# A change to a kernel

A Trainium2 kernel in raw Bass. Each change is traced through the code before it is run; then its result is given, and at the end why.

## The inputs

From the reference program:

~~~python
kernel_name = 'mk_xattn_ffn_d1_seqx_r2_b27d78'
~~~

The reference program's inputs, by name, type and shape:

~~~text
x: float32 [8, 512, 1024]
ctx_2048: float32 [8, 512, 1024]
itok_BxS_0_1023: int32 [8, 512]
L0_xattn_W_kvc: float32 [1024, 256]
L0_xattn_W_dq: float32 [1024, 384]
L0_xattn_W_uq: float32 [384, 2048]
L0_xattn_W_qr: float32 [384, 1024]
L0_xattn_W_uk: float32 [256, 2048]
L0_xattn_W_kr: float32 [256, 64]
L0_xattn_W_uv: float32 [256, 2048]
L0_xattn_W_o: float32 [2048, 1024]
L0_ffn_ln_gamma: float32 [1024]
L0_ffn_ln_beta: float32 [1024]
L0_ffn_spline_bases: float32 [64, 16, 16]
L0_ffn_spline_slopes: float32 [64, 16, 16]
L0_ffn_output_scale: float32 [64]
~~~

## The kernel

This version passes the check below. Parts that the changes do not touch are left out, as marked.

~~~python
from contextlib import ExitStack
import concourse.bass as bass
from concourse import mybir
F32 = mybir.dt.float32
F32R = mybir.dt.float32r
BF16 = mybir.dt.bfloat16
I32 = mybir.dt.int32
U32 = mybir.dt.uint32
ALU = mybir.AluOpType
ACT = mybir.ActivationFunctionType
AX = mybir.AxisListType
P = 128
# ... lines 13 to 19 left out
SLICE = 16
NT = 64
CLUSTERS = 8
def xattn_ffn_kernel(nc, x, ctx_in, seg, w_kvc, w_dq, w_uq, w_qr, w_uk, w_kr, w_uv, w_o,
# ... lines 24 to 29 left out
    TT = T // P
    DB = D // P
    CB, QB = KVC // P, QC // P
    HQ = 4
    NQ = H // HQ
    SCALE = 1.0 / float(P + R) ** 0.5
    NTOK = B * T // P
    assert T == HALF and HQ * HR == P and 2 * R == P and D == 2 * HALF and NT * SLICE == D
# ... lines 38 to 43 left out
    def pos_a(b, q, k):
        if isinstance(q, int) and q == 0 and k == 0:
            return b * AN + 2
        return b * AN + A0 + q * AQ + k
    def pos_b(b, q, k):
        if isinstance(q, int) and q == 0 and k == 0:
# ... lines 50 to 59 left out
    def rope_no(b, q):
        return b * (NQ + 1) + (0 if isinstance(q, int) and q == 0 else 1 + q)
    def rope_base(b, q):
        return b * NR + (0 if isinstance(q, int) and q == 0 else 1 + 4 * q)
    def tile_no(b, q, i, qt):
        return b * H * TT + (q * HQ + i) * TT + qt
    NF = 25
    NL = 5
    with ExitStack() as ctx:
# ... lines 69 to 86 left out
        PT = [sb("probsT_hi", [P, TT, T], F32R), sb("probsT_lo", [P, TT, T], F32R)]
# ... lines 88 to 134 left out
        xsl = sb("x_slice", [P, NTOK, SLICE])
# ... lines 136 to 197 left out
        s_turn, s_pthi, s_ptlo = sem("probs_turned"), sem("probsT_hi_done"), sem("probsT_lo_done")
# ... lines 199 to 203 left out
        s_f = sem("ffn_steps")
# ... lines 205 to 263 left out
        def _(sp):
            def load_dq(b):
                if not (isinstance(b, int) and b == 0):
                    wait_apart(sp, fullD, pos_av(b - 1, NQ - 1, HQ - 1) + 1)
                sp.dma_start(wD[:, :, :], wdq_v).then_inc(s_wd[0], 16)
            def load_kvc(b):
                if isinstance(b, int) and b == 0:
# ... lines 271 to 275 left out
            def load_xs(b, j):
                if j >= 2:
                    wait_apart(sp, fullT, b * TN + 2 * (j - 2) + 2)
                elif isinstance(b, int) and b == 1:
                    for half in range(2):
                        wait_apart(sp, s_wo[half], 16 * PAIRS)
                elif not (isinstance(b, int) and b == 0):
                    wait_apart(sp, fullT, b * TN)
                src = x_t[b, j] if j < TT else c_t[b, j - TT]
                sp.dma_start(xs[:, j % 2, :], src).then_inc(s_xs[j % 2], 16)
            def head_no(b, q, i):
                return b * H + q * HQ + i
            def raw_uq(q, i, to):
                h, slot = q * HQ + i, i % 2
                sp.dma_start(to[:, slot], wuq_v[:, :, bass.ds(h * P, P)]).then_inc(s_uqr[slot], 16)
            def raw_uk(q, i, to):
                h, slot = q * HQ + i, i % 2
                sp.dma_start(to[:, slot], wuk_v[:, :, bass.ds(h * P, P)]).then_inc(s_ukr[slot], 16)
# ... lines 294 to 299 left out
            def put_uq(q, i, n):
                slot = i % 2
                wait_apart(sp, s_wuq[slot], 16 * n)
                sp.dma_start(flat(uq_dram[bass.ds(q * HQ + i, 1)]),
                             wuq[:, slot].rearrange("p s c n -> p (s c n)").bitcast(F32)).then_inc(s_uqs[slot], 16)
            def put_uk(q, i, n):
                slot = i % 2
                wait_apart(sp, s_wuk[slot], 16 * n)
                sp.dma_start(flat(uk_dram[bass.ds(q * HQ + i, 1)]),
                             wuk[:, slot].rearrange("p s c n -> p (s c n)").bitcast(F32)).then_inc(s_uks[slot], 16)
# ... lines 310 to 322 left out
            def raw_o(q, pair):
                n = q * 2 + pair
                if pair == 0 and isinstance(q, int):
# ... lines 326 to 333 left out
            def load_uq(b, q, i, at):
                quad, j = at
                slot = i % 2
                wait_apart(sp, fullA, pos_a(b, quad, 1 + j) + 1)
                sp.dma_start(wuq[:, slot].rearrange("p s c n -> p (s c n)").bitcast(F32),
                             flat(uq_dram[bass.ds(q * HQ + i, 1)])).then_inc(s_wuq[slot], 16)
            def load_uk(b, q, i, at):
                quad, j = at
                slot = i % 2
                wait_apart(sp, fullB, pos_b(b, quad, 1 + j) + 1)
                sp.dma_start(wuk[:, slot].rearrange("p s c n -> p (s c n)").bitcast(F32),
                             flat(uk_dram[bass.ds(q * HQ + i, 1)])).then_inc(s_wuk[slot], 16)
# ... lines 346 to 354 left out
            def load_o(b, q, pair, half):
                n = q * 2 + pair
                if isinstance(q, int) and q == 0 and pair == 0:
# ... lines 358 to 363 left out
            def stack_head(b, q, i):
                n = rope_no(b, q)
                if not (isinstance(b, int) and b == 0 and isinstance(q, int) and q == 0):
                    wait_apart(sp, s_S, tile_no(b, q, i, 0) - (HQ - 1) * TT)
                wait_apart(sp, s_rhi, n + 1)
                wait_apart(sp, s_rlo, n + 1)
                src = slice(i * HR, (i + 1) * HR)
                for lo, part in ((0, rh[:, :, :].bitcast(F32)), (R, rr[:, :, :])):
                    for j in range(2):
                        sp.dma_start(stack[lo + j * HR:lo + (j + 1) * HR, i, :].bitcast(F32),
                                     part[src, j, :]).then_inc(s_stack[i], 16)
            gamma_v = gamma.rearrange("(a n) -> a n", a=1).broadcast_to([P, D])
            def ffn_loads(b, q):
                if isinstance(q, int):
                    wait_apart(sp, fullA, b * AN + 4)
                    wait_apart(sp, fullB, b * BN + 3)
# ... lines 380 to 386 stand in the diff
                if isinstance(b, int) and b == 0:
                    for i in range(HQ):
                        stack_head(b, q, i)
                    return
                load_qr(b, q, nxt)
                stack_head(b, q, 0)
                ffn_loads(b, q)
                load_uq(b, q, 2, (q, 0))
                for i in range(1, HQ - 1):
                    stack_head(b, q, i)
                load_uk(b, q, 2, (q, 0))
                if not isinstance(q, int):
                    load_o(b, q - 1, 1, 0)
                stack_head(b, q, HQ - 1)
            def ffn_stores(b, q):
# ... lines 402 to 404 left out
                wait_apart(sp, s_f, k * NF + 17)
                sp.dma_start(flat(oh_dram[bass.ds(k, 1)]), oh[:, :]).then_inc(s_oh, 16)
            def heads(b, q, nxt, q0):
                load_uq(b, q, 3, (q, 1))
                load_uk(b, q, 3, (q, 1))
                if not q0:
# ... lines 411 to 426 left out
            def heads0(q, nxt, q0):
                n = 2 * q
                if not q0:
                    put_o(q - 1, 1, 0)
                split_after(q, 2, n + 2, (nxt, 0))
                if not q0:
# ... lines 433 to 443 left out
            load_xs(0, 0)
            load_xs(0, 1)
# ... lines 446 to 449 left out
            load_xs(0, 2)
            load_xs(0, 3)
# ... lines 452 to 456 left out
            load_xs(0, 4)
            load_xs(0, 5)
            load_kvc(0)
            load_xs(0, 6)
            load_xs(0, 7)
# ... lines 462 to 479 left out
            raw_uv(1, uv_raw)
            def body(b, first, last):
                if first:
                    heads0(0, 1, True)
                    with sp.Fori(1, NQ) as q:
                        into(b, q, (q + 1) % NQ)
                        split_after(q, 1, 2 * q + 1, (q, 3))
                        heads0(q, (q + 1) % NQ, False)
                    split_after(0, 1, 2 * NQ + 1, None)
                    put_o(NQ - 1, 1, 0)
                    put_o(NQ - 1, 1, 1)
# ... lines 491 to 504 stand in the diff
                    load_o(b, NQ - 1, 1, 1)
                if not last:
                    load_xs(b + 1, 2)
                    load_xs(b + 1, 3)
                    load_dq(b + 1)
                    load_xs(b + 1, 4)
                    load_xs(b + 1, 5)
                    load_kvc(b + 1)
                    load_kr(b + 1)
                    load_xs(b + 1, 6)
                    load_xs(b + 1, 7)
# ... lines 516 to 520 left out
                    if first:
                        for slot in range(2):
                            wait_apart(sp, s_uqs[slot], 16 * (H // 2 + 1))
                            wait_apart(sp, s_uks[slot], 16 * (H // 2 + 1))
                            wait_apart(sp, s_wos[slot], 16 * PAIRS)
# ... lines 526 to 548 left out
        def _(pool):
# ... lines 550 to 565 left out
            def masks(b, first):
                if not first:
                    wait_apart(pool, s_sm, b * H * TT)
                    wait_apart(pool, s_turn, b * H * TT)
                else:
                    for slot in range(2):
                        wait_apart(pool, s_wuq[slot], 16)
                        wait_apart(pool, s_wuk[slot], 16)
                pool.dma_start(segi[:, :], seg_v[b], allow_slow_non_contiguous=True).then_inc(s_seg, 16)
                wait_apart(pool, s_seg, 16 * (b + 1))
                c = Chain(pool, s_mask, b * NM)
                c.do(pool.iota(kidi, [[1, T]], base=0, channel_multiplier=0))
                c.do(pool.tensor_copy(kidx, kidi))
                c.do(pool.tensor_copy(segf[:, 0, :], segi[:, :]))
                c.do(pool.tensor_scalar(segf[:, 1, :], segf[:, 0, :], -float(LOOKBACK), None, ALU.add))
                for t in range(TT):
                    lo, hi = mtmp[:, 0, :], mtmp[:, 1, :]
                    c.do(pool.tensor_scalar(lo, kidx, segf[:, 1, t:t + 1], None, ALU.is_ge))
                    c.do(pool.tensor_scalar(hi, kidx, segf[:, 0, t:t + 1], None, ALU.is_le))
# ... lines 585 to 592 stand in the diff
                wait_apart(pool, s_rhi, rope_no(b, k) + 1)
                pool.tensor_tensor(rr[:, :, :], rr[:, :, :], rh[:, :, :].bitcast(F32), ALU.subtract)\
                    .then_inc(s_rlo, 1)
            def k_rope_lo(b):
                wait_apart(pool, s_rhi, b * (NQ + 1) + 2)
                pool.tensor_tensor(krl[:, :], rt[:, :], krh[:, :].bitcast(F32), ALU.subtract)\
                    .then_inc(s_rlo, 1)
            def wo_lo(q, pair, half):
                n = (q * 2 + pair) * 2 + half
                wait_apart(pool, s_woh, n + 1)
                pool.tensor_tensor(WO[:, half, 1], xs[:, :, half * HALF:(half + 1) * HALF],
                                   WO[:, half, 0].bitcast(F32), ALU.subtract).then_inc(s_wo[half], 16)
# ... lines 605 to 622 left out
            def ffn_rstds(b, t):
                base = (b * TT + t) * NF
                wait_apart(pool, s_f, base + 4)
                pool.tensor_tensor(mv2[:, 3:4], mv2[:, 2:3], nhalf[:, :], ALU.pow).then_inc(s_rstd2, 1)
                wait_apart(pool, s_f, base + 9)
                pool.tensor_tensor(mv2[:, 7:8], mv2[:, 6:7], nhalf[:, :], ALU.pow).then_inc(s_rstd2, 1)
            def ffn_sums(b, t, x1):
                k = b * TT + t
                wait_apart(pool, s_f, k * NF + 10)
                pool.tensor_tensor(fy, fy, x1, ALU.add).then_inc(s_fpool, 1)
                wait_apart(pool, s_sign, k + 1)
                pool.tensor_tensor(fs, fs, ssb[:, :], ALU.mult).then_inc(s_fpool, 1)
            def ffn_select(b, t):
                base = (b * TT + t) * NF
                wait_apart(pool, s_f, base + 17)
                pool.tensor_tensor(fs.rearrange("p (t j) -> p t j", j=SLICE),
# ... lines 639 to 645 stand in the diff
            pool.dma_start(ssf, ss_dram.rearrange("(a t) j -> a (t j)", a=1).broadcast_to([P, D]))\
                .then_inc(s_ssb, 16)
            wait_apart(pool, s_ssb, 16)
            setup(pool.tensor_copy(ssb[:, :], ssf))
            qr_lo(0, qr_raw0)
            for i in range(2):
                uq_lo(0, i, uq_raw0)
                uk_lo(0, i, uk_raw0)
            uv_lo(0, uv_raw0)
            masks(0, True)
            rope_lo(0, 0)
            k_rope_lo(0)
            def split_quad(q, q0):
                uq_lo(q, 2, uq_raw)
                uk_lo(q, 2, uk_raw)
                if not q0:
                    wo_lo(q - 1, 1, 1)
                qr_lo(q + 1, qr_raw)
                uq_lo(q, 3, uq_raw)
                uk_lo(q, 3, uk_raw)
                wo_lo(q, 0, 0)
                uq_lo(q + 1, 0, uq_raw)
                uk_lo(q + 1, 0, uk_raw)
# ... lines 669 to 682 stand in the diff
                        uq_lo(q, 1, uq_raw)
                        uk_lo(q, 1, uk_raw)
                        wo_lo(q - 1, 1, 0)
                        split_quad(q, False)
                    else:
                        ffn(q)
                if first:
                    uq_lo(NQ, 1, uq_raw)
                    uk_lo(NQ, 1, uk_raw)
# ... lines 692 to 698 stand in the diff
            batches(pool, body)
            for t in range(TT):
                ffn_rstds(B - 1, t)
                ffn_sums(B - 1, t, acc[:, t, :])
                ffn_select(B - 1, t)
            wait_apart(pool, fullD, B * DN)
            wait_apart(pool, fullC, B * CN)
            wait_apart(pool, fullA, B * AN)
            wait_apart(pool, fullB, B * BN)
            c = Chain(pool, s_iota, 0)
            c.do(pool.iota(rampi[:, 0:GRID], [[1, GRID]], base=0, channel_multiplier=0))
# ... lines 710 to 714 left out
            rows = out.rearrange("b s (t j) -> (b s t) j", j=SLICE)
            wait_apart(pool, s_z, 16 * NTOK)
            for k in range(NTOK):
                if k % 8 == 0:
                    wait_apart(pool, s_gv, NG0 + (k // 8 + 1) * NGG)
                pool.indirect_dma_start(rows, bass.IndirectOffsetOnAxis(ap=idxi[:, k:k + 1], axis=0),
# ... lines 721 to 723 left out
        def _(act):
            def stage_turned(b, j, ctx_side):
                for half in range(2):
                    k = (TT * 2 if ctx_side else 0) + 2 * j + half
                    act.wait_ge(fullT, b * TN + k + 1)
                    if k == 0 and not (isinstance(b, int) and b <= 1):
                        act.wait_ge(s_f, (b - 1) * TT * NF)
                        act.wait_ge(s_fpool, (b - 1) * TT * 3)
                        act.wait_ge(s_z, 16 * (b - 1) * TT)
                    if k == 0 and isinstance(b, int) and b == 0:
                        act.wait_ge(s_setup, 9)
                    if k == 0 and isinstance(b, int) and b == 1:
                        for slot in range(2):
                            act.wait_ge(s_wuq[slot], 16 * (H // 2 + 1))
                            act.wait_ge(s_wuk[slot], 16 * (H // 2 + 1))
# ... lines 739 to 750 left out
            def uq_hi(q, i, n, raw, at=None):
                slot = i % 2
                act.wait_ge(s_uqr[slot], 16 * n)
                if at is not None:
                    quad, j = at
                    act.wait_ge(fullA, pos_a(0, quad, 1 + j) + 1)
                    act.wait_ge(s_uqs[slot], 16 * (n - 1))
                act.activation(wuq[:, slot, 0], raw[:, slot], ACT.Copy).then_inc(s_uqh, 1)
            def uk_hi(q, i, n, raw, at=None):
                slot = i % 2
                act.wait_ge(s_ukr[slot], 16 * n)
                if at is not None:
                    quad, j = at
                    act.wait_ge(fullB, pos_b(0, quad, 1 + j) + 1)
                    act.wait_ge(s_uks[slot], 16 * (n - 1))
                act.activation(wuk[:, slot, 0], raw[:, slot], ACT.Copy).then_inc(s_ukh, 1)
# ... lines 767 to 786 left out
            def q_hi(b, q, i):
                act.wait_ge(fullA, pos_a(b, q, 1 + i) + 1)
                if not (isinstance(q, int) and q == 0 and i == 0):
# ... lines 790 to 794 left out
            def values(b, q, *kts):
                for kt in kts:
                    act.wait_ge(fullD, pos_v(b, q, kt) + 1)
                    act.activation(V[0][:, kt, :], psD[:, :], ACT.Copy).then_inc(s_vhi, 1)
# ... lines 799 to 816 left out
            def turned(b, q, i, qt):
                act.wait_ge(s_turn, tile_no(b, q, i, qt) + 1)
                act.activation(PT[0][:, :, qt * P:(qt + 1) * P],
                               psT[qt % 2][:, :].rearrange("p (c n) -> p c n", c=TT), ACT.Copy)\
                   .then_inc(s_pthi, 1)
            def attended(b, q, i):
                act.wait_ge(fullD, pos_av(b, q, i) + 1)
                act.activation(attn[0][:, i, :], psD[:, :], ACT.Copy).then_inc(s_ahi, 1)
            def wo_hi(q, pair, half):
# ... lines 826 to 828 left out
                if not (isinstance(q, int) and q == 0 and pair == 0):
# ... lines 830 to 833 left out
            def sign(b, t):
                act.wait_ge(s_f, (b * TT + t) * NF + 11)
                act.activation(fs, fx, ACT.Sign).then_inc(s_sign, 1)
            def prologue(b, first):
                for j in range(0 if first else 2, TT):
                    stage_turned(b, j, False)
                if first:
# ... lines 841 to 855 left out
                rope_hi(b, 0, not first)
# ... lines 857 to 862 left out
            def body(b, first, last):
                def head(q, i, q0, nxt=None):
                    head0 = q0 and i == 0
                    before = (q, i - 1) if i > 0 else (q - 1, HQ - 1)
                    ahead = (q, i + 2) if i < 2 else (q + 1, i - 2)
                    n_ahead = 2 * q + 2 if i < 2 else 2 * q + 3
                    if not head0:
                        normalise(b, *before, 3)
                        turned(b, *before, 2)
                    expo(b, q, i, 0)
                    if i == 1:
                        values(b, q, 2)
                    if nxt is not None:
                        rope_hi(b, nxt, True)
                    normalise(b, q, i, 0)
                    if not head0:
                        turned(b, *before, 3)
                    expo(b, q, i, 1)
                    if i == 1:
                        values(b, q, 3)
                    if first:
# ... lines 884 to 894 stand in the diff
                        uk_hi(*ahead, n_ahead, uk_raw, (q, i))
                        if i == 1:
                            qr_hi(q + 1, qr_raw, q)
                        if i == 2:
                            uv_hi(q + 1, uv_raw, q)
                    normalise(b, q, i, 2)
                    if i < HQ - 1:
                        q_hi(b, q, i + 1)
                        k_hi(b, q, i + 1)
                    elif nxt is not None:
                        q_hi(b, nxt, 0)
# ... lines 906 to 911 stand in the diff
                        if first and not q0:
                            wo_hi(q - 1, 1, 1)
                        values(b, q, 1)
                    if first and i == 1:
                        wo_hi(q, 0, 0)
                    if first and i == 2:
                        wo_hi(q, 0, 1)
                    if first and i == HQ - 1:
                        wo_hi(q, 1, 0)
                for i in range(HQ - 1):
                    head(0, i, True)
                with act.Fori(1, NQ) as q:
                    head(q - 1, HQ - 1, False, q)
                    for i in range(HQ - 1):
                        head(q, i, False)
                head(NQ - 1, HQ - 1, False)
                normalise(b, NQ - 1, HQ - 1, 3)
                turned(b, NQ - 1, HQ - 1, 2)
                turned(b, NQ - 1, HQ - 1, 3)
                if first:
                    wo_hi(NQ - 1, 1, 1)
                if not last:
                    stage_turned(b + 1, 0, False)
                    stage_turned(b + 1, 1, False)
                attended(b, NQ - 1, HQ - 1)
                if not last:
                    prologue(b + 1, False)
            batches(act, body)
            for t in range(TT):
                sign(B - 1, t)
# ... lines 942 to 947 left out
        def _(dve):
            def norm_stats(b, t):
                xt = xs[:, t % 2, :]
                dve.wait_ge(s_xs[t % 2], 16 * (b * TT + t // 2 + 1))
                if not (isinstance(b, int) and b == 0 and t == 0):
                    dve.wait_ge(s_ln, (b * TT + t) * NL)
                c = Chain(dve, s_ln, (b * TT + t) * NL)
                for h in range(2):
                    c.do(dve.bn_stats(st[:, h, :], xt[:, h * HALF:(h + 1) * HALF]), wait=h == 1)
                c.do(dve.bn_aggr(mv[:, 0:2], st[:, :, :].rearrange("p a s -> p (a s)")))
                c.do(dve.tensor_scalar(mv[:, 2:3], mv[:, 1:2], LN_EPS, None, ALU.add), wait=False)
            def norm_x(b, t):
                xt = xs[:, t % 2, :]
                dve.wait_ge(s_rstd, b * TT + t + 1)
                dve.tensor_scalar(xt, xt, mv[:, 0:1], mv[:, 3:4], ALU.subtract, ALU.mult).then_inc(s_ln, 1)
# ... lines 963 to 981 left out
            def rope_q(b, q):
                n = rope_no(b, q)
                c = Chain(dve, s_rope, rope_base(b, q))
                if not (isinstance(n, int) and n == 0):
# ... lines 986 to 991 left out
                if not (isinstance(n, int) and n == 0):
# ... lines 993 to 1016 left out
            def mask_scores(b, q, i, qt, head0, very_first=False):
                n = tile_no(b, q, i, qt)
                if head0 and qt == 0:
# ... lines 1020 to 1028 left out
            def turned_lo(b, q, i, qt):
                dve.wait_ge(s_pthi, tile_no(b, q, i, qt) + 1)
                hi = PT[0][:, :, qt * P:(qt + 1) * P]
                dve.tensor_tensor(PT[1][:, :, qt * P:(qt + 1) * P],
                                  psT[qt % 2][:, :].rearrange("p (c n) -> p c n", c=TT),
                                  hi.bitcast(F32), ALU.subtract).then_inc(s_ptlo, 1)
            def attended_lo(b, q, i):
                dve.wait_ge(s_ahi, b * H + q * HQ + i + 1)
                dve.tensor_tensor(attn[1][:, i, :], psD[:, :], attn[0][:, i, :].bitcast(F32), ALU.subtract)\
                   .then_inc(freeD, 1)
            def add_out(b, q, pair, w, first_add=False):
                half, t = w // TT, w % TT
                if first_add:
                    dve.wait_ge(s_acc, 16 * TT * (b + 1))
                dve.wait_ge(fullC, pos_o(b, q, pair, w) + 1)
                a = acc[:, t, half * HALF:(half + 1) * HALF]
                dve.tensor_tensor(a, a, psC[:, :], ALU.add).then_inc(freeC, 1)
# ... lines 1046 to 1050 left out
            def ffn_chunks(b, t, x1, tail):
                k = b * TT + t
                c = Chain(dve, s_f, k * NF)
                def stats_x():
                    if not tail:
# ... lines 1056 to 1061 left out
                def aggregate_x():
                    c.do(dve.bn_aggr(mv2[:, 0:2], st2[:, :, :].rearrange("p a s -> p (a s)")))
                    c.do(dve.tensor_scalar(mv2[:, 2:3], mv2[:, 1:2], LN_EPS, None, ALU.add), wait=False)
                def norm():
                    dve.wait_ge(s_rstd2, 2 * k + 1)
                    if not (isinstance(k, int) and k == 0):
                        dve.wait_ge(s_z, z_before(k))
                    c.do(dve.tensor_scalar(fy, x1, mv2[:, 0:1], mv2[:, 3:4], ALU.subtract, ALU.mult))
                def stats_norm():
                    for h in range(2):
                        c.do(dve.bn_stats(st2[:, h, :], fy[:, h * HALF:(h + 1) * HALF]), wait=h == 1)
                def aggregate_norm():
                    c.do(dve.bn_aggr(mv2[:, 4:6], st2[:, :, :].rearrange("p a s -> p (a s)")))
                    c.do(dve.tensor_scalar(mv2[:, 6:7], mv2[:, 5:6], LN_EPS, None, ALU.add), wait=False)
                def scale_in():
                    wait_apart(dve, s_gam, 16 * (k + 1) if not tail else 16 * ((B - 1) * TT + 1))
                    c.do(dve.scalar_tensor_tensor(out=fx, in0=fy, scalar=mv2[:, 4:5], in1=gb_end if tail else gb,
                                                  op0=ALU.subtract, op1=ALU.mult))
                def shift_in():
# ... lines 1081 to 1084 left out
                    assert c.n == 11
                def score_tiles():
                    dve.wait_ge(s_fpool, k * 3 + 2)
                    c.do(dve.tensor_reduce(ts[:, :], fs.rearrange("p (t j) -> p t j", j=SLICE), AX.X, ALU.add))
                def choose():
# ... lines 1090 to 1092 left out
                    c.do(dve.scalar_tensor_tensor(out=key[:, :].rearrange("p (c t) -> p c t", c=CLUSTERS),
                                                  in0=wide, scalar=4096.0,
                                                  in1=tie[:, :].rearrange("p (c t) -> p c t", c=CLUSTERS),
                                                  op0=ALU.mult, op1=ALU.add))
                    c.do(dve.scalar_tensor_tensor(out=key[:, :], in0=ts[:, :], scalar=float(NT // CLUSTERS),
                                                  in1=key[:, :], op0=ALU.mult, op1=ALU.add))
                    c.do(dve.tensor_reduce(kmax[:, :], key[:, :], AX.X, ALU.max))
                    if not (isinstance(k, int) and k == 0):
                        dve.wait_ge(s_oh, z_before(k))
                    c.do(dve.tensor_scalar(oh[:, :], key[:, :], kmax[:, 0:1], None, ALU.is_equal), wait=False)
                    assert c.n == 17
                def take_slice():
# ... lines 1105 to 1110 stand in the diff
                    c.do(dve.scalar_tensor_tensor(out=cand[:, 0, :], in0=oh[:, :], scalar=mm[:, 0:1],
                                                  in1=cand[:, 2, :], op0=ALU.mult, op1=ALU.add), wait=False)
                    c.do(dve.scalar_tensor_tensor(out=cand[:, 1, :], in0=oh[:, :], scalar=mm[:, 1:2],
                                                  in1=cand[:, 2, :], op0=ALU.mult, op1=ALU.subtract))
# ... lines 1115 to 1123 stand in the diff
                qc_lo(b, 0, psA, freeA)
                qc_lo(b, 1, psB, freeB)
                qc_lo(b, 2, psA, freeA)
            def prologue(b):
                rope_q(b, 0)
                kvc_lo(b, 0, psB, freeB)
                kvc_lo(b, 1, psA, freeA)
                rope_k(b)
                q_lo(b, 0, 0)
                k_lo(b, 0, 0)
            for t in range(TT):
                norm_stats(0, t)
                norm_x(0, t)
# ... lines 1137 to 1146 left out
            for w in range(2):
                dve.wait_ge(s_seta, 2 + w)
                dve.tensor_tensor(wkrs[:, w, 1], wkrr[:, w], wkrs[:, w, 0].bitcast(F32), ALU.subtract)\
                   .then_inc(s_wkrd, 8)
            dve.wait_ge(s_const, 32)
            dve.wait_ge(s_setup, 9)
            queries_down(0)
            prologue(0)
            def body(b, first, last):
                def head(q, i, q0, nxt=None, ffn=None):
                    head0 = q0 and i == 0
# ... lines 1158 to 1164 stand in the diff
                            add_out(b, q - 1, qt // 3, (5 + qt) % 8)
                        if i == 1 and not q0:
                            add_out(b, q - 1, 1, 1 + qt)
                        if i == 2 and qt == 3:
                            add_out(b, q, 0, 0, q0)
                        elif i == 2 and not q0:
                            add_out(b, q - 1, 1, 5 + qt)
                        if i == HQ - 1:
                            add_out(b, q, 0, 1 + qt)
                    def add_before():
                        if i == 0 and not q0:
                            add_out(b, q - 1, 0, 4)
                        if i == 1 and not q0:
                            add_out(b, q - 1, 1, 0)
                        if i == 2 and not q0:
                            add_out(b, q - 1, 1, 4)
                        if i == HQ - 1:
                            add_out(b, q, 0, 0, first_quad)
                    first_quad = isinstance(q, int) and q == 0
# ... lines 1184 to 1186 left out
                    mask_scores(b, q, i, 0, head0, vf)
                    if not head0:
                        turned_lo(b, *before, 2)
                    invert(b, q, i, 0)
                    if i == 1:
                        values_lo(b, q, 2)
                    piece(0)
                    add(0)
                    mask_scores(b, q, i, 1, head0, vf)
                    if not head0:
                        turned_lo(b, *before, 3)
                    invert(b, q, i, 1)
                    if i == 1:
                        values_lo(b, q, 3)
                    piece(1)
                    add(1)
# ... lines 1203 to 1209 stand in the diff
                        values_lo(b, 0, 0)
                    add(2)
                    mask_scores(b, q, i, 3, head0, vf)
                    if i < HQ - 1:
                        q_lo(b, q, i + 1)
                        k_lo(b, q, i + 1)
                    elif nxt is not None:
                        q_lo(b, nxt, 0)
# ... lines 1218 to 1223 stand in the diff
                    if i == 0:
                        values_lo(b, q, 1)
# ... lines 1226 to 1243 stand in the diff
                turned_lo(b, NQ - 1, HQ - 1, 3)
                add_out(b, NQ - 1, 0, 6)
                add_out(b, NQ - 1, 0, 7)
                if first:
                    for t in range(2):
                        norm_stats(b + 1, t)
                        norm_x(b + 1, t)
                attended_lo(b, NQ - 1, HQ - 1)
                for t in range(TT):
                    if t == TT - 1 and not last:
                        queries_down(b + 1)
                    add_end(b, t, 0)
                    if t < 2 and not last:
                        norm_stats(b + 1, t + 2)
                    add_end(b, t, 1)
                    if t < 2 and not last:
                        norm_x(b + 1, t + 2)
                    if last:
                        for step in ffn_chunks(b, t, acc[:, t, :], True):
                            for slot in step:
                                for part in slot:
                                    part()
                if not last:
# ... lines 1267 to 1279 left out
            c.do(dve.tensor_tensor(fu, xsl[:, :, :], per_tile(fin[:, :, 0]), ALU.subtract))
# ... lines 1281 to 1293 left out
            for m in range(4):
                rows = slice(m * 8, (m + 1) * 8)
                eq = eqb[:, (m % 2) * 2048:(m % 2 + 1) * 2048]
                cells = fg[:, rows, :].rearrange("p k (j a) -> p (k j) a", a=1)
# ... lines 1298 to 1320 left out
                c.do(dve.tensor_tensor(fd[:, rows], bs[:, m, :, 1, :], fl[:, rows], ALU.mult))
                c.do(dve.tensor_tensor(fd[:, rows], fd[:, rows], bs[:, m, :, 0, :], ALU.add))
                c.do(dve.tensor_tensor(fd[:, rows], fd[:, rows],
                                       fin[:, rows, 2].rearrange("p (k a) -> p k a", a=1)
                                       .broadcast_to([P, 8, SLICE]), ALU.mult), wait=False)
            assert c.n == NG, c.n
        @block.tensor
        def _(pe):
            def turn_stage(b, j, ctx_side):
                jj = j + (TT if ctx_side else 0)
                if ctx_side:
                    pe.wait_ge(s_xs[j % 2], 16 * (b * TT + 2 + j // 2 + 1))
                else:
                    pe.wait_ge(s_ln, (b * TT + j + 1) * NL)
                for half in range(2):
                    k = 2 * jj + half
                    if k >= 2:
                        pe.wait_ge(freeT, b * TN + k - 1)
                    elif not (isinstance(b, int) and b == 0):
                        pe.wait_ge(s_ptlo, b * H * TT - 1 + k)
                    for c in range(4):
                        blk = 4 * half + c
                        mm_ = pe.transpose(psT[k % 2][:, c * P:(c + 1) * P],
                                           xs[:, j % 2, blk * P:(blk + 1) * P], ident)
                    mm_.then_inc(fullT, 1)
            def wait_free(free, n):
                if not (isinstance(n, int) and n == 0):
# ... lines 1348 to 1390 left out
            def values(b, q, *kts):
                pe.wait_ge(s_wuv, 16 * (b * NQ + q + 1))
                for kt in kts:
                    wait_free(freeD, pos_v(b, q, kt))
                    for c in range(CB):
                        for a, s in ((0, 0), (0, 1), (1, 0)):
                            mm_ = pe.matmul(psD[:, :], kvc[a][:, c, kt * P:(kt + 1) * P], wuv[:, s, c, :],
                                            start=c + s + a == 0, stop=c == CB - 1 and a == 1)
                    mm_.then_inc(fullD, 1)
            def scores(b, q, i, qt, very_first):
                n = tile_no(b, q, i, qt)
                if qt == 0:
# ... lines 1403 to 1405 left out
                    if i == 0 and isinstance(q, int):
# ... lines 1407 to 1419 left out
            def turn_probs(b, q, i, qt):
                n = tile_no(b, q, i, qt)
                pe.wait_ge(s_prob, n + 1)
                if not (isinstance(n, int) and n < 2):
                    pe.wait_ge(s_ptlo, n - 1)
                for c in range(TT):
                    mm_ = pe.transpose(psT[qt % 2][:, c * P:(c + 1) * P], E[:, qt, c * P:(c + 1) * P], ident)
                mm_.then_inc(s_turn, 1)
            def attend(b, q, i):
                pe.wait_ge(s_ptlo, tile_no(b, q, i, TT - 1) + 1)
                pe.wait_ge(freeD, pos_av(b, q, i))
                for kt in range(TT):
                    for v, p in ((0, 0), (0, 1), (1, 0)):
                        mm_ = pe.matmul(psD[:, :], V[v][:, kt, i * P:(i + 1) * P], PT[p][:, kt, :],
                                        start=kt == 0 and v + p == 0, stop=kt == TT - 1 and v == 1)
                mm_.then_inc(fullD, 1)
# ... lines 1436 to 1441 left out
            def out_proj(b, q, pair, w):
                half, t = w // TT, w % TT
                if t == 0:
                    pe.wait_ge(s_wo[half], 16 * ((b * NQ + q) * 2 + pair + 1))
                if w == 0:
                    pe.wait_ge(freeD, pos_av(b, q, 2 * pair + 1) + 1)
                wait_free(freeC, pos_o(b, q, pair, w))
                project(psC, pair, half, t).then_inc(fullC, 1)
# ... lines 1450 to 1474 left out
            for j in range(TT):
                turn_stage(0, j, False)
            down_q(0)
            turn_stage(0, 0, True)
            turn_stage(0, 1, True)
            rope_queries(0, 0)
            turn_stage(0, 2, True)
            turn_stage(0, 3, True)
            down_kv(0)
            into_heads(0)
            def body(b, first, last):
                def head(q, i, q0, nxt=None):
                    head0 = q0 and i == 0
                    vf = first and head0
                    before = (q, i - 1) if i > 0 else (q - 1, HQ - 1)
                    def out(qt):
                        if i == 0 and not q0:
                            out_proj(b, q - 1, qt // 3, (5 + qt) % 8)
                        if i == 1 and not q0:
                            out_proj(b, q - 1, 1, 1 + qt)
                        if i == 2 and qt == 3:
                            out_proj(b, q, 0, 0)
                        elif i == 2 and not q0:
                            out_proj(b, q - 1, 1, 5 + qt)
                        if i == HQ - 1:
                            out_proj(b, q, 0, 1 + qt)
                    quad, j = (q, i + 1) if i < HQ - 1 else (nxt, 0)
                    scores(b, q, i, 0, vf)
                    if not head0:
                        turn_probs(b, *before, 2)
                    if i == 1:
                        values(b, q, 2)
                    out(0)
                    if quad is not None:
                        queries(b, quad, j)
                    scores(b, q, i, 1, vf)
                    if not head0:
                        turn_probs(b, *before, 3)
                    if i == 1:
                        values(b, q, 3)
                    out(1)
# ... lines 1516 to 1528 stand in the diff
                    out(3)
                    if i == 0:
                        values(b, q, 1)
                for i in range(HQ - 1):
                    head(0, i, True)
                with pe.Fori(1, NQ) as q:
                    rope_queries(b, q)
                    head(q - 1, HQ - 1, False, q)
                    for i in range(HQ - 1):
                        head(q, i, False)
                head(NQ - 1, HQ - 1, False)
# ... lines 1540 to 1551 stand in the diff
                    if t < TT - 1:
                        out_end(b, t, 0)
                        out_end(b, t, 1)
                if not last:
                    down_q(b + 1)
                    turn_stage(b + 1, 0, True)
                    turn_stage(b + 1, 1, True)
                out_end(b, TT - 1, 0)
                out_end(b, TT - 1, 1)
                if not last:
                    rope_queries(b + 1, 0)
                    turn_stage(b + 1, 2, True)
                    turn_stage(b + 1, 3, True)
# ... lines 1565 to 1567 left out
            pe.wait_ge(s_f, NTOK * NF)
# ... lines 1569 to 1598 left out
def wait_apart(eng, sem, n):
    eng.wait_ge(sem, n)
    if not isinstance(n, int):
        eng.sem_inc(WAITS_APART[0], 1)
# ... lines 1603 to 1606 left out
    def do(self, ins, wait=True):
# ... lines 1608 to 1615 left out
def _rotary_tables(length, half):
    import numpy as _np
    steps = _np.arange(half, dtype=_np.float32) / _np.float32(half)
    inv = (_np.float32(1.0) / _np.power(_np.float32(10000.0), steps)).astype(_np.float32)
# ... lines 1620 to 1622 left out
def kernel(**inputs):
# ... lines 1624 to 1631 left out
    for name, a in data:
        arrays[f"in_{name}_dram"] = a
        args.append(nc.dram_tensor(f"in_{name}_dram", a.shape, _mybir.dt.from_np(a.dtype), kind="ExternalInput").ap())
    for i, (shape, dtype) in enumerate(_OUTS):
        dt = _mybir.dt.from_np(_np.dtype(dtype))
        args.append(nc.dram_tensor(f"out_{i}_dram", shape, dt, kind="ExternalOutput").ap())
# ... lines 1638 to 1641 left out
~~~

## The check

Each version is built for the chip and then run in the instruction-level simulator with its race detector on. The run must end, and the outputs must be finite and agree with the reference within bounds. A version can fail by a data race, a semaphore race, a deadlock, NaN or inf, wrong values, a read of memory that it has not written, or a refusal by the build. The simulator fills memory that was never written with NaN and refuses most reads of bytes that still belong to an earlier tile.

## Change 1, to the kernel above

~~~diff
--- before.py
+++ after.py
@@ -380,7 +380,7 @@
                     wait_apart(sp, s_x1, 16 * TT * b)
                     sp.dma_start(fsel, o_t[b - 1, q]).then_inc(s_x1in, 16)
                 else:
-                    wait_apart(sp, s_f, ((b - 1) * TT + q) * NF)
+                    wait_apart(sp, s_f, ((b - 1) * TT + q) * NF - 7)
                     sp.dma_start(fsel, flat(o_t[b - 1, bass.ds(q, 1)])).then_inc(s_x1in, 16)
                 sp.dma_start(gb, gamma_v).then_inc(s_gam, 16)
             def into(b, q, nxt):
@@ -491,14 +491,14 @@
                     load_xs(1, 0)
                     load_xs(1, 1)
                 else:
+                    if not last:
+                        load_xs(b + 1, 0)
+                        load_xs(b + 1, 1)
                     heads(b, 0, 1, True)
                     with sp.Fori(1, NQ) as q:
                         into(b, q, (q + 1) % NQ)
                         heads(b, q, (q + 1) % NQ, False)
-                    if not last:
-                        load_xs(b + 1, 0)
-                        load_xs(b + 1, 1)
-                    else:
+                    if last:
                         wait_apart(sp, fullT, B * TN)
                         sp.dma_start(gb_end, gamma_v).then_inc(s_gam, 16)
                     load_o(b, NQ - 1, 1, 0)
@@ -585,8 +585,8 @@
                     c.do(pool.tensor_tensor(lo, lo, hi, ALU.mult))
                     c.do(pool.tensor_scalar(mask[:, t, :], lo, 1.0, -NEG, ALU.subtract, ALU.mult))
                 assert c.n == NM
-            def rstds(b):
-                for t in range(TT):
+            def rstds(b, tiles):
+                for t in tiles:
                     wait_apart(pool, s_ln, (b * TT + t) * NL + 4)
                     pool.tensor_tensor(mv[:, 3:4], mv[:, 2:3], nhalf[:, :], ALU.pow).then_inc(s_rstd, 1)
             def rope_lo(b, k):
@@ -639,7 +639,7 @@
                                    fx.rearrange("p (t j) -> p t j", j=SLICE),
                                    onehot_wide(), ALU.mult).then_inc(s_fpool, 1)
             pool.dma_start(sl[0:NT, :], slopes.rearrange("t j g -> t (j g)")).then_inc(s_sl, 16)
-            rstds(0)
+            rstds(0, range(TT))
             wait_apart(pool, s_seta, 1)
             pool.dma_start(ss_dram, sgn64[0:NT, :]).then_inc(s_ssd, 16)
             wait_apart(pool, s_ssd, 16)
@@ -669,14 +669,18 @@
                 uv_lo(q + 1, uv_raw)
                 wo_lo(q, 0, 1)
             def body(b, first, last):
-                def ffn(q):
+                def ffn(q, rows=False):
                     ffn_rstds(b - 1, q)
+                    if rows:
+                        rstds(b + 1, [0])
                     ffn_sums(b - 1, q, fsel)
                     ffn_select(b - 1, q)
+                    if rows:
+                        rstds(b + 1, [1])
                 if first:
                     split_quad(0, True)
                 else:
-                    ffn(0)
+                    ffn(0, not last)
                 with pool.Fori(1, NQ) as q:
                     rope_lo(b, q)
                     if first:
@@ -692,7 +696,7 @@
                     wo_lo(NQ - 1, 1, 0)
                     wo_lo(NQ - 1, 1, 1)
                 if not last:
-                    rstds(b + 1)
+                    rstds(b + 1, range(0 if first else 2, TT))
                     masks(b + 1, False)
                     rope_lo(b + 1, 0)
                     k_rope_lo(b + 1)
@@ -884,11 +888,10 @@
                         uq_hi(*ahead, n_ahead, uq_raw, (q, i))
                     normalise(b, q, i, 1)
                     expo(b, q, i, 2)
-                    if not head0:
+                    late = q0 and i == 1
+                    if not head0 and not late:
                         attended(b, *before)
                     turned(b, q, i, 0)
-                    if i == 1 and not first:
-                        sign(b - 1, q)
                     if head0:
                         values(b, 0, 0)
                     if first:
@@ -906,6 +909,10 @@
                         k_hi(b, nxt, 0)
                     turned(b, q, i, 1)
                     expo(b, q, i, 3)
+                    if i == 1 and not first:
+                        sign(b - 1, q)
+                    if late:
+                        attended(b, *before)
                     if i == 0:
                         if not q0:
                             values(b, q, 0)
@@ -1105,6 +1112,10 @@
                     xk = xsl[:, k, :]
                     wait_apart(dve, s_fpool, k * 3 + 3)
                     c.do(dve.tensor_reduce(xk, fs.rearrange("p (t j) -> p j t", j=SLICE), AX.X, ALU.add))
+                    assert c.n == NF - 7
+                def range_of_slice():
+                    xk = xsl[:, k, :]
+                    c.n = NF - 7
                     c.do(dve.tensor_reduce(mm[:, 0:1], xk, AX.X, ALU.min), wait=False)
                     c.do(dve.tensor_reduce(mm[:, 1:2], xk, AX.X, ALU.max), wait=False)
                     c.do(dve.tensor_scalar(cand[:, 2, :], oh[:, :], 1.0, -BIG, ALU.subtract, ALU.mult))
@@ -1115,9 +1126,13 @@
                     c.do(dve.tensor_tensor(run[:, 0, :], run[:, 0, :], cand[:, 0, :], ALU.min), wait=False)
                     c.do(dve.tensor_tensor(run[:, 1, :], run[:, 1, :], cand[:, 1, :], ALU.max))
                     assert c.n == NF
+                later = [[range_of_slice] if slot == 1 else [] for slot in range(4)]
+                if isinstance(t, int) and t == 0 and not tail:
+                    return [[[stats_x, aggregate_x], [], [norm], []], [[stats_norm, aggregate_norm], [scale_in], [shift_in], []],
+                            [[score_tiles], [choose], [], [take_slice]], later]
                 return [[[stats_x, aggregate_x], [norm], [stats_norm, aggregate_norm], []],
                         [[], [scale_in], [shift_in], []],
-                        [[score_tiles], [choose], [], [take_slice]]]
+                        [[score_tiles], [choose], [], [take_slice]], later]
             def z_before(k):
                 return 16 * k
             def queries_down(b):
@@ -1158,7 +1173,7 @@
                     vf = first and head0
                     before = (q, i - 1) if i > 0 else (q - 1, HQ - 1)
                     def piece(slot):
-                        for part in (ffn[i % len(ffn)][slot] if ffn else ()):
+                        for part in (ffn[i][slot] if ffn else ()):
                             part()
                     def add(qt):
                         if i == 0 and not q0:
@@ -1203,7 +1218,8 @@
                     mask_scores(b, q, i, 2, head0, vf)
                     invert(b, q, i, 2)
                     piece(2)
-                    if not head0:
+                    late = q0 and i == 1
+                    if not head0 and not late:
                         attended_lo(b, *before)
                     turned_lo(b, q, i, 0)
                     if head0:
@@ -1218,6 +1234,8 @@
                         k_lo(b, nxt, 0)
                     turned_lo(b, q, i, 1)
                     invert(b, q, i, 3)
+                    if late:
+                        attended_lo(b, *before)
                     if i == 0 and not q0:
                         values_lo(b, q, 0)
                     piece(3)
@@ -1226,18 +1244,20 @@
                 def steps(q):
                     return None if first else ffn_chunks(b - 1, q, fsel, False)
                 ffn = steps(0)
+                if not first and not last:
+                    rows = [[lambda: norm_stats(b + 1, 0), lambda: norm_x(b + 1, 0)],
+                            [lambda: norm_stats(b + 1, 1), lambda: norm_x(b + 1, 1)]]
+                    for step, part in zip((6, 7, 10, 11), rows[0] + rows[1]):
+                        ffn[step // TT][step % TT].append(part)
                 for i in range(HQ - 1):
                     head(0, i, True, None, ffn)
                 with dve.Fori(1, NQ) as q:
-                    head(q - 1, HQ - 1, False, q)
+                    head(q - 1, HQ - 1, False, q, steps(q - 1))
                     ffn = steps(q)
                     for i in range(HQ - 1):
                         head(q, i, False, None, ffn)
-                def rows(t):
-                    return [lambda: norm_stats(b + 1, t), lambda: norm_x(b + 1, t)]
-                early = not first and not last
-                head(NQ - 1, HQ - 1, False, None,
-                     [[rows(0)[0:1], rows(0)[1:2] + rows(1)[0:1], rows(1)[1:2], []]] if early else None)
+                head(NQ - 1, HQ - 1, False, None, steps(NQ - 1))
+                add_out(b, NQ - 1, 0, 4)
                 add_out(b, NQ - 1, 0, 4)
                 turned_lo(b, NQ - 1, HQ - 1, 2)
                 add_out(b, NQ - 1, 0, 5)
@@ -1516,13 +1536,16 @@
                     if quad is not None:
                         keys(b, quad, j)
                     scores(b, q, i, 2, vf)
-                    if not head0:
+                    late = q0 and i == 1
+                    if head0:
+                        values(b, 0, 0)
+                    elif not late:
                         attend(b, *before)
-                    else:
-                        values(b, 0, 0)
                     turn_probs(b, q, i, 0)
                     out(2)
                     scores(b, q, i, 3, vf)
+                    if late:
+                        attend(b, *before)
                     turn_probs(b, q, i, 1)
                     if i == 0 and not q0:
                         values(b, q, 0)
@@ -1540,12 +1563,20 @@
                 turn_probs(b, NQ - 1, HQ - 1, 2)
                 out_proj(b, NQ - 1, 0, 5)
                 turn_probs(b, NQ - 1, HQ - 1, 3)
-                out_proj(b, NQ - 1, 0, 6)
-                out_proj(b, NQ - 1, 0, 7)
-                if not last:
+                if first:
+                    out_proj(b, NQ - 1, 0, 6)
+                    out_proj(b, NQ - 1, 0, 7)
                     turn_stage(b + 1, 0, False)
                     turn_stage(b + 1, 1, False)
-                attend(b, NQ - 1, HQ - 1)
+                    attend(b, NQ - 1, HQ - 1)
+                else:
+                    if not last:
+                        turn_stage(b + 1, 0, False)
+                    out_proj(b, NQ - 1, 0, 6)
+                    if not last:
+                        turn_stage(b + 1, 1, False)
+                    out_proj(b, NQ - 1, 0, 7)
+                    attend(b, NQ - 1, HQ - 1)
                 for t in range(TT):
                     if not last and t >= 2:
                         turn_stage(b + 1, t, False)
~~~

### Trace

1. The hunks in order.
 - sp `ffn_loads`: the wait before reloading `fsel` drops from `(k)*NF` to `(k)*NF - 7` on `s_f`.
 - sp body: `load_xs(b+1, 0/1)` moves ahead of `heads` in non-first batches (`xs`, `s_xs`, `fullT`).
 - pool: `rstds(b, tiles)`; rows 0 and 1 are interleaved in `ffn(0, not last)` (`s_ln`, `s_rstd`, `mv`).
 - act `head`: `sign` moves after `expo(…,3)`; `attended(before)` moves there too when `late = q0 and i == 1` (`psD`, `attn`, `fullD`).
 - dve `ffn_chunks`: split at `NF - 7`, with a fourth step `later`, and a stretched layout for t = 0 (`s_f`, `mm`, `cand`, `run`).
 - dve `head`: `ffn[i]` indexing; `attended_lo` late (`freeD`).
 - dve body: `rows` put into `ffn`; the last heads take `steps(...)`; one more `add_out(b, NQ - 1, 0, 4)` (`psC`, `acc`, `freeC`).
 - pe `head`: `attend(before)` moves after `scores(…,3)` when late (`PT`, `V`, `psD`).
 - pe body end: `turn_stage` interleaved with `out_proj` 6 and 7 in non-first batches (`psT`, `psC`).

2. `ffn_loads`. With NF = 25, the wait becomes 18 of the previous tile's steps. Does anyone read `fsel` after step 18? Its readers are `stats_x`, `norm` (`fy = x1 - …`) and pool's `fy + x1`. The Chain count at `score_tiles` is past 11, and `score_tiles` waits `s_fpool >= k*3 + 2`, which is after pool's `fy + x1`. Step 18, `take_slice`, is later still. `gb` is read by `scale_in`, before 11. The early reload closes.

3. The early `load_xs(b+1, 0)`. For b + 1 >= 2 its wait is `fullT >= (b+1)*TN`, that is, every transpose of batch b, with context rows included, has finished reading `xs`. Those transposes are issued in the previous prologue, so the wait can be met at the head of body b. `norm_stats(b+1, 0)` waits `s_xs[0] >= 16*((b+1)*TT + 1)`. In the non-first batches, wo no longer passes through `xs`. This closes on the printed lines.

4. The rows. `zip((6, 7, 10, 11), …)` gives `ffn[1][2]`, `ffn[1][3]`, `ffn[2][2]`, `ffn[2][3]`. The dve order is therefore `shift_in`, `norm_stats(0)`, then `norm_x(0)`; later `norm_stats(1)`, then `take_slice`, `norm_x(1)`. The pool order is `ffn_rstds`, `rstds(b+1,[0])`, sums, select, `rstds([1])`. `take_slice` waits `s_fpool k*3+3`, which pool reaches before row 1's `rstds`, and `norm_x(1)` follows `take_slice`. No cycle forms.

5. The split of `ffn_chunks`. A fresh Chain starts at 0; `range_of_slice` sets `c.n = NF - 7` and ends at NF. `ffn` now has four lists, so `ffn[i]` for i = 0..3 is in range. The loop calls `steps(q-1)` for head 3 of quad q-1, and `steps(NQ-1)` serves the tail, so each tile gets all four steps. `oh` is rewritten only by the next tile's `choose`, later in dve order with the chain's waits. This closes as far as printed.

6. `late` on pe: `q0` and i = 1, in every batch including batch 0. Is `PT` still intact when the delayed `attend` reads it? `PT` is one pair of tiles, `[P, TT, T]`, and each head rewrites the columns `qt*P:(qt+1)*P`. For head 1 of quad 0 the pe order is now:
 - `scores(…,2)`
 - `turn_probs(b, 0, 1, 0)`, whose last transpose does `.then_inc(s_turn, 1)`
 - `out(2)`, `scores(…,3)`
 - `attend(b, 0, 0)`
 - `turn_probs(b, 0, 1, 1)`.

 `attend(b,0,0)` reads `PT[p][:, kt, :]`, all T columns of both parts, and these should be head 0's.

7. The writer of those columns is act `turned(b, q, i, 0)`, left where it was: `act.wait_ge(s_turn, tile_no(b, q, i, qt) + 1)`, then a copy into `PT[0][:, :, 0:P]`. In batch 0, `tile_no(0,0,1,0)` is TT = 4 (T = HALF = 512, P = 128), so the wait is `s_turn >= 5`. Pe meets it with `turn_probs(0,0,1,0)`, which now stands before `attend(0,0,0)`. Formerly `attend(0,0,0)` stood before that transpose, and matmuls complete in program order, as the Trainium skill's TensorE page states, so `s_turn >= 5` implied that the read was over. That protection is gone.

8. Does something else hold `turned` back? Act used to issue `attended(before)`, which waits `fullD >= pos_av(…)+1`, before `turned(…,0)`. It is now skipped there for `late` and issued after `expo(…,3)`. Dve likewise: `turned_lo(b,q,1,0)` writes `PT[1][:, :, 0:P]` after `s_pthi >= 5`, with `attended_lo` moved after it. `expo(…,2)` precedes `turned(…,0)` but depends only on `scores(…,2)`, which precedes the attend. In the other direction, `attend` waits `s_ptlo >= tile_no(0,0,0,3)+1 = 4` and `freeD`; neither orders it before the act write. No edge exists either way, so act writes `PT[0]` columns 0..127 while, or before, pe reads them. The same holds for `PT[1]` from dve. The queries 0..127 of head 0 would get head 1's probabilities. This is a data race on SBUF in batch 0, head 1.

9. Can the late order hang first? Pe's `attend` needs `s_ptlo >= 4`, from dve's `turned_lo(…,0,3)`, issued in slot 1 of head 1. `scores(…,3)` does not wait for the attend's consumers on the lines visible, though part of `scores` is left out. Act's `attended` comes after `turned(…,1)` and `expo(…,3)`; `turned(…,1)` needs `turn_probs(…,1)`, which is after `attend` on pe and needs no `attended`. The D sequence, values 2, values 3, attend, is unchanged, so `pos_av` stays right. No hang shows.

10. The doubled `add_out(b, NQ - 1, 0, 4)`. Is the first copy needed? In the head with i = 3, `add_before` takes w = 0 and the printed `add(0)`, `add(1)`, `add(2)` take w = 1, 2, 3. In the loop, w = 4 is taken once by the next head 0's `add_before`. At the tail the old single call took w = 4. Pe's `out(0..3)` at i = 3 produces w = 1..4, one `project` each. So the new call adds `psC` twice.

11. Its consequence: the first copy increments `freeC`; pe's `out_proj(b, NQ-1, 0, 5)` waits `freeC` through `wait_free` and may write `psC` while dve's second copy reads it. The second copy waits only `fullC >= pos_o(4)+1`, already met. `turn_probs(…,2)` before it needs only `s_prob` and the `s_ptlo` of tile 0. This is a second race on `psC`, a PSUM bank shared by a TensorE write and a VectorE read. `acc` is also wrong even when the timing is kind, and `freeC` is one further ahead after each batch.

12. Pe tail in non-first batches: `turn_stage(b+1,0)` waits `s_ptlo` up to the last tile; dve issues `turned_lo(…,3)` after `add_out` 5 and before 6, and `out_proj` 5 is already issued. No cycle.

13. Weighing: the `PT` overwrite is met first, in batch 0, head 1, and is unordered on every schedule. The `psC` double add comes at the end of batch 0, also a race, with wrong values behind it. The race detector is on, so the forecast is a data race on the probabilities tile.

Verdict before the run: it fails with a data race (chance of passing: 2 in 100).

### Result

The version failed with a data race.

~~~text
RaceCondition: Single-core race (core 0)
WRITE(probsT_hi) without proper synchronization with prior op READ(probsT_hi) which is PE instruction #266, but this WRITE is only synchronized with PE instructions through #258.
Prior Instruction I-7377 :  PE Matmult out=[dt.float32@psD_set:[[512, 128], [1, 512]]] in=[dt.float32r@probsT_hi_set:[[2048, 128], [1, 512]], dt.float32r@values_lo_set:[[2048, 128], [1, 128]]] start_tensor_calc=False stop_tensor_calc=False tile_size=(128, 128) tile_position=(0, 0) 
Current Instruction I-2325 : ACT Activation wait:S[probs_turned]>=5 out=[dt.float32r@probsT_hi_set:[[2048, 128], [512, 4], [1, 128]]] in=[dt.float32@psT0_set:[[512, 128], [1, 512]], 0, 1, 0] func=ActivationFunctionType.Copy  update:S[probsT_hi_done]++1
~~~

## Trying a fix

Steps 7 and 8 found this: the `attend` read of `probsT_hi`, prior I-7377, is unordered with `turned`'s `probs_turned` >= 5 write, I-2325. The late `attend` must precede `turn_probs(b, q, i, 0)`, whose increment guards both parts. Step 10's doubled `add_out` goes too.

~~~diff
--- before.py
+++ after.py
@@ -1259,5 +1259,4 @@
                 head(NQ - 1, HQ - 1, False, None, steps(NQ - 1))
                 add_out(b, NQ - 1, 0, 4)
-                add_out(b, NQ - 1, 0, 4)
                 turned_lo(b, NQ - 1, HQ - 1, 2)
                 add_out(b, NQ - 1, 0, 5)
@@ -1542,9 +1541,11 @@
                     elif not late:
                         attend(b, *before)
-                    turn_probs(b, q, i, 0)
+                    if not late:
+                        turn_probs(b, q, i, 0)
                     out(2)
                     scores(b, q, i, 3, vf)
                     if late:
                         attend(b, *before)
+                        turn_probs(b, q, i, 0)
                     turn_probs(b, q, i, 1)
                     if i == 0 and not q0:
~~~

`s_turn` >= 5 now implies that `attend(0, 0, 0)` has read `PT`, and `turned_lo` follows through `s_pthi`; the same holds in later batches. `scores(..., 3)` still precedes the late `attend`. The new risk is a left-out wait in `scores` that needs `turned(..., 0)`, which would hang. One `add_out` per projection restores the `freeC` count. Another fault in the early rows or the split chunks could still show, though the printed waits close. Chance of passing: 80 in 100.

The patched version passed the check.

The patched version passed: the check found neither the race on `PT` nor a hang from the left-out waits of `scores`. It was not run on a chip. The patch cures the fault. It gives up issuing `turn_probs(b, q, i, 0)` before `scores(b, q, i, 3, vf)` in the late head, and the late `attend` stays behind those scores. Dropping the doubled `add_out` was not tested alone. The try's "must precede" is too strict: a wait on ACT for the late `attend`'s `fullD` count before `turned(b, q, i, 0)` would also order both writes of `PT` after the read, DVE's through `s_pthi`. That was not run, and whether it could hang rests partly on left-out lines of `scores`.

## Why change 1 failed

The rule is that a wait covers only what is ordered before the increments that it counts, directly or through other waits. It comes from the code and the message. Before the change `attend(b, *before)` stood ahead of the transpose, and ACT's `attended(b, *before)`, with its wait on `fullD`, stood ahead of `turned`.

For `psC`, one projection allows one `add_out`: the first releases the bank through `freeC`, so a second reads what PE may be rewriting.

A chip could be harmed: engines run independently, and the Trainium skill's overview calls unsynchronised access to the same memory a real hazard.

The trace in hindsight. The forecast was right, and steps 6 to 8 decided it. Step 8's claim about `expo` and step 9's about `scores` and the D positions rest partly on left-out lines, as do step 4's finding of no cycle, since most of `shift_in` is left out, and step 5's fresh Chain count. The pass of the patched version, which keeps the orders of steps 2 to 5 and 12, bears out their closings in the simulator. Step 9 judged an order that the patched version changes, with `turn_probs(b, q, i, 0)` moved, so its pass does not settle it. Steps 10 and 11 named a second fault, the doubled `add_out(b, NQ - 1, 0, 4)`. The patched version has only one such call, and what the doubled call does alone was not run.

To carry over. When a matmul that reads a shared buffer is moved later on its queue, find which semaphore increments used to follow it, and check that some wait, direct or through another engine, still orders the next writer of that buffer after the read.
